# Order of the Bw transpose relative to the W3 transposes, in PE, ACT and DVE and in the shared transpose-bank schedule

A Trainium2 kernel in raw Bass, reviewed for correctness before it was run.

## The reference

~~~python
import numpy as np
import jax
import jax.numpy as jnp
def _softmax(x, axis=-1):
    return jax.nn.softmax(x, axis=axis)
def _gelu(x):
    return jax.nn.gelu(x, approximate=True)
def _silu(x):
    return jax.nn.silu(x)
def _sigmoid(x):
    return jax.nn.sigmoid(x)
def _layernorm(x, axis=-1, eps=1e-05):
    m = jnp.mean(x, axis=axis, keepdims=True)
    v = jnp.var(x, axis=axis, keepdims=True)
    return (x - m) / jnp.sqrt(v + eps)
def _scatter_add(tgt, idx, src, axis=0):
    return tgt.at[idx].add(src)
def _segment_sum(src, seg, n):
    return jax.ops.segment_sum(src, seg, n)
kernel_name = 'mk_cond_resid_d4_seqx_r8_194fab'
def setup_inputs(seed: int=0):
    np.random.seed(seed)
    _w = jnp.asarray
    def _rec_inputs():
        import jax
        import jax.numpy as jnp
        _rk = jax.random.key(seed)
        x = -7.109e-05 + 0.9999 * jax.random.normal(jax.random.fold_in(_rk, 1), (8, 128, 512), jnp.float32)
        _lenS = 128 - jax.random.randint(jax.random.fold_in(_rk, 7), (8,), 0, max(1, 128 // 4) + 1, jnp.int32)
        _lenS2 = 128 - jax.random.randint(jax.random.fold_in(_rk, 8), (8,), 0, max(1, 128 // 4) + 1, jnp.int32)
        itok_B_0_15 = jax.random.randint(jax.random.fold_in(_rk, 11), (8,), 0, 16, jnp.int32)
        condB_coeff = 0.00219231 + 0.0100837 * jax.random.normal(jax.random.fold_in(_rk, 12), (8,), jnp.float32)
        itok_B_3_7 = jax.random.randint(jax.random.fold_in(_rk, 14), (8,), 3, 8, jnp.int32)
        itok_B_0_2 = jax.random.randint(jax.random.fold_in(_rk, 15), (8,), 0, 3, jnp.int32)
        _validS = jnp.arange(128)[None, :] < _lenS[:, None]
        _validS2 = jnp.arange(128)[None, :] < _lenS2[:, None]
        _causal = jnp.tril(jnp.ones((128, 128), dtype=bool))
        mask_Bx4096x4096_ik1 = jnp.where(jnp.ones((8, 512, 512), dtype=bool), 1, 0).astype(jnp.int32)
        return (x, itok_B_0_15, condB_coeff, itok_B_3_7, itok_B_0_2, mask_Bx4096x4096_ik1)
    x, itok_B_0_15, condB_coeff, itok_B_3_7, itok_B_0_2, mask_Bx4096x4096_ik1 = _rec_inputs()
    def _L0_cond_setup():
        import jax, jax.numpy as jnp
        import numpy as np
        SCALING = 16.0 / 16
        key = jax.random.key(seed)
        k1, k2, k3, k4, k5 = jax.random.split(key, 5)
        B, S, D_IN, D_OUT, R, N_ADPT = (8, 256, 512, 512, 16, 16)
        x = jax.random.normal(k1, (B, S, D_IN), dtype=jnp.float32)
        adapter_indices = jax.random.randint(k2, (B,), 0, N_ADPT, dtype=jnp.int32)
        W = jax.random.normal(k3, (D_IN, D_OUT), dtype=jnp.float32) * 0.02
        lora_A = jax.random.normal(k4, (N_ADPT, D_IN, R), dtype=jnp.float32) * 0.02
        lora_B = jax.random.normal(k5, (N_ADPT, R, D_OUT), dtype=jnp.float32) * 0.02
        return {'x': x, 'adapter_indices': adapter_indices, 'W': W, 'lora_A': lora_A, 'lora_B': lora_B}
    _L0_cond_all = _L0_cond_setup()
    _L0_cond_in = {k: v for k, v in _L0_cond_all.items() if k in ('W', 'lora_A', 'lora_B')}
    del _L0_cond_all
    def _L1_cond_setup():
        import jax, jax.numpy as jnp
        import numpy as np
        B, S, D_IN, D_OUT = (4, 64, 512, 512)
        key = jax.random.key(seed)
        k1, k2, k3, k4, k5 = jax.random.split(key, 5)
        hidden_states = jax.random.normal(k1, (B, S, D_IN), dtype=jnp.float32)
        W = jax.random.normal(k2, (D_OUT, D_IN), dtype=jnp.float32) * 0.02
        b = jax.random.normal(k3, (D_OUT,), dtype=jnp.float32) * 0.02
        coeff = jax.random.normal(k4, (B,), dtype=jnp.float32) * 0.01
        mask = jax.random.randint(k5, (B, D_IN, D_OUT), 0, 2, dtype=jnp.int32)
        return {'hidden_states': hidden_states, 'W': W, 'b': b, 'coeff': coeff, 'mask': mask}
    _L1_cond_all = _L1_cond_setup()
    _L1_cond_in = {k: v for k, v in _L1_cond_all.items() if k in ('W', 'b')}
    del _L1_cond_all
    def _L2_cond_setup():
        import jax, jax.numpy as jnp
        import numpy as np
        RANK = 16
        ALPHA = 16.0
        SCALING = ALPHA / RANK
        N_ADAPTERS = 8
        IN_F = 512
        OUT_F = 512
        BATCH = 4
        SEQ = 256
        key = jax.random.key(seed)
        kx, ka, kb, ki = jax.random.split(key, 4)
        x = jax.random.normal(kx, (BATCH, SEQ, IN_F), dtype=jnp.float32)
        A = jax.random.normal(ka, (N_ADAPTERS, OUT_F, RANK), dtype=jnp.float32) * 0.02
        B = jax.random.normal(kb, (N_ADAPTERS, RANK, IN_F), dtype=jnp.float32) * 0.02
        adapter_ids = jax.random.randint(ki, (BATCH,), 0, N_ADAPTERS, dtype=jnp.int32)
        return {'x': x, 'A': A, 'B': B, 'adapter_ids': adapter_ids}
    _L2_cond_all = _L2_cond_setup()
    _L2_cond_in = {k: v for k, v in _L2_cond_all.items() if k in ('A', 'B')}
    del _L2_cond_all
    def _L3_cond_setup():
        import jax, jax.numpy as jnp
        import numpy as np
        B, S, D_IN, D_OUT = (4, 256, 512, 512)
        R, NUM_LABELERS = (32, 5)
        LORA_SCALING = 16 / 32
        key = jax.random.key(seed)
        k1, k2, k3, k4, k5 = jax.random.split(key, 5)
        x = jax.random.normal(k1, (B, S, D_IN), dtype=jnp.float32)
        labeler_index = jax.random.randint(k2, (B,), 0, NUM_LABELERS, dtype=jnp.int64)
        W = jax.random.normal(k3, (D_OUT, D_IN), dtype=jnp.float32) * 0.02
        lora_A = jax.random.normal(k4, (NUM_LABELERS, D_IN, R), dtype=jnp.float32) * 0.02
        lora_B_w = jax.random.normal(k5, (D_OUT, R), dtype=jnp.float32) * 0.02
        return {'x': x, 'labeler_index': labeler_index, 'W': W, 'lora_A': lora_A, 'lora_B_w': lora_B_w}
    _L3_cond_all = _L3_cond_setup()
    _L3_cond_in = {k: v for k, v in _L3_cond_all.items() if k in ('W', 'lora_A', 'lora_B_w')}
    del _L3_cond_all
    return {'x': x, 'itok_B_0_15': itok_B_0_15, 'condB_coeff': condB_coeff, 'itok_B_3_7': itok_B_3_7, 'itok_B_0_2': itok_B_0_2, 'mask_Bx4096x4096_ik1': mask_Bx4096x4096_ik1, 'L0_cond_W': _L0_cond_in['W'], 'L0_cond_lora_A': _L0_cond_in['lora_A'], 'L0_cond_lora_B': _L0_cond_in['lora_B'], 'L1_cond_W': _L1_cond_in['W'], 'L1_cond_b': _L1_cond_in['b'], 'L2_cond_A': _L2_cond_in['A'], 'L2_cond_B': _L2_cond_in['B'], 'L3_cond_W': _L3_cond_in['W'], 'L3_cond_lora_A': _L3_cond_in['lora_A'], 'L3_cond_lora_B_w': _L3_cond_in['lora_B_w']}
def reference(x, itok_B_0_15, condB_coeff, itok_B_3_7, itok_B_0_2, mask_Bx4096x4096_ik1, L0_cond_W, L0_cond_lora_A, L0_cond_lora_B, L1_cond_W, L1_cond_b, L2_cond_A, L2_cond_B, L3_cond_W, L3_cond_lora_A, L3_cond_lora_B_w):
    import jax
    import jax.numpy as jnp
    def _L0_cond_ref(x, adapter_indices, W, lora_A, lora_B):
        import jax, jax.numpy as jnp
        import numpy as np
        SCALING = 16.0 / 16
        base_out = jnp.einsum('bsi,io->bso', x, W)
        A = lora_A[adapter_indices]
        Bm = lora_B[adapter_indices]
        xr = jnp.einsum('bsi,bir->bsr', x, A)
        lora_out = jnp.einsum('bsr,bro->bso', xr, Bm)
        return base_out + lora_out * SCALING
    def _L1_cond_ref(hidden_states, W, b, coeff, mask):
        import jax, jax.numpy as jnp
        import numpy as np
        B, S, D_IN, D_OUT = (4, 64, 512, 512)
        output = jnp.einsum('bsi,oi->bso', hidden_states, W) + b
        sign = (2 * mask - 1).astype(hidden_states.dtype)
        diff = jnp.einsum('bsi,bio->bso', hidden_states, sign)
        return output + diff * coeff[:, None, None]
    def _L2_cond_ref(x, A, B, adapter_ids):
        import jax, jax.numpy as jnp
        import numpy as np
        RANK = 16
        ALPHA = 16.0
        SCALING = ALPHA / RANK
        N_ADAPTERS = 8
        IN_F = 512
        OUT_F = 512
        BATCH = 4
        SEQ = 256
        B_sel = B[adapter_ids]
        A_sel = A[adapter_ids]
        Bx = jnp.einsum('bni,bri->bnr', x, B_sel)
        out = jnp.einsum('bnr,bor->bno', Bx, A_sel)
        return out * SCALING
    def _L3_cond_ref(x, labeler_index, W, lora_A, lora_B_w):
        import jax, jax.numpy as jnp
        import numpy as np
        B, S, D_IN, D_OUT = (4, 256, 512, 512)
        R, NUM_LABELERS = (32, 5)
        LORA_SCALING = 16 / 32
        base = jnp.einsum('bsi,oi->bso', x, W)
        labelers_A = lora_A[labeler_index]
        low = jnp.einsum('bsi,bir->bsr', x, labelers_A)
        delta = jnp.einsum('bsr,or->bso', low, lora_B_w) * LORA_SCALING
        return base + delta
    x = x + _L0_cond_ref(x, itok_B_0_15, L0_cond_W, L0_cond_lora_A, L0_cond_lora_B)
    x = x + _L1_cond_ref(x, L1_cond_W, L1_cond_b, condB_coeff, mask_Bx4096x4096_ik1)
    x = x + _L2_cond_ref(x, L2_cond_A, L2_cond_B, itok_B_3_7)
    x = x + _L3_cond_ref(x, itok_B_0_2, L3_cond_W, L3_cond_lora_A, L3_cond_lora_B_w)
    return x
_drawn_inputs = setup_inputs
def setup_inputs(seed=0):
    import zlib
    import numpy as np
    out = dict(_drawn_inputs(seed))
    spreads = {}
    factors = {'L1_cond_b': 3.687, 'L3_cond_lora_A': 2.709, 'L3_cond_lora_B_w': 2.677}
    for name, (base, spread) in spreads.items():
        noise = np.random.default_rng([zlib.crc32(name.encode()), seed]).standard_normal(out[name].shape)
        drawn = base * np.exp(spread * noise) if base else spread * noise
        out[name] = jnp.asarray(drawn.astype(out[name].dtype))
    for name, factor in factors.items():
        out[name] = (out[name] * factor).astype(out[name].dtype)
    return out
~~~

## The kernel before

This version failed with a data race:

~~~text
RaceCondition: Single-core race (core 0)
WRITE(x2_nat) without proper synchronization with prior op WRITE(x2_nat) which is Pool instruction #18, but this WRITE is only synchronized with Pool instructions through #15.
Prior Instruction I-438 :  PL TensorCopy wait:S[in_bw]>=16 out=[dt.float32@x2_nat_set:[[1024, 128], [128, 4], [1, 32]]] in=[dt.float32@x2_nat_set+512:[[1024, 128], [1, 128]]]  update:S[bw_ok]++1
Current Instruction I-901 : DVE TensorTensor wait:S[l1_full]>=1 out=[dt.float32@x2_nat_set:[[1024, 128], [1, 512]]] in=[dt.float32@p_l1_set:[[512, 128], [1, 512]], dt.float32@bias_bc_set:[[512, 128], [1, 512]]] op=AluOpType.add  update:S[x2_ok]++1
~~~

~~~python
from contextlib import ExitStack
import concourse.bass as bass
from concourse import mybir
F32 = mybir.dt.float32
F32R = mybir.dt.float32r
I32 = mybir.dt.int32
ALU = mybir.AluOpType
ACT = mybir.ActivationFunctionType
def build(nc, x, idx0, coeff, idx2, idx3, mask, W0, A0, B0, W1, bias, A2, B2, W3, A3, Bw, out):
    P = 128
    NB, S, D = x.shape
    C = D // P
    PAIRS = NB // 2
    R0 = A0.shape[2]
    R2 = A2.shape[2]
    R3 = A3.shape[2]
    HALF = P // 2
    assert S == P and R0 == 16 and R2 == 16 and R3 == 32 and NB * R2 == P
    ctx = ExitStack()
    with ctx:
        def sb(name, shape, dt=F32):
            return ctx.enter_context(nc.sbuf_tensor(name, shape, dt))
        def ps(name, shape):
            return ctx.enter_context(nc.psum_tensor(name, shape, F32))
        def sem(name):
            return ctx.enter_context(nc.semaphore(name))
        def f32(ap):
            return ap.bitcast(F32)
        x_nat = sb("x_nat", [P, 2, 2, D])
        stage_a = sb("stage_a", [P, C, D])
        stage_b = sb("stage_b", [P, C, D])
        w0_hi, w0_lo = sb("w0_hi", [P, C, D], F32R), sb("w0_lo", [P, C, D], F32R)
        w1_t = sb("w1_t", [P, C, D])
        w3_hi, w3_lo = sb("w3_hi", [P, C, D], F32R), sb("w3_lo", [P, C, D], F32R)
        xt_hi, xt_lo = sb("xt_hi", [P, C, 2 * P], F32R), sb("xt_lo", [P, C, 2 * P], F32R)
        pair_a = sb("pair_a_hi", [P, C, 2 * P], F32R), sb("pair_a_lo", [P, C, 2 * P], F32R)
        pair_b = sb("pair_b_hi", [P, C, 2 * P], F32R), sb("pair_b_lo", [P, C, 2 * P], F32R)
        def x1_of(p):
            return pair_b if p == 0 else pair_a
        def xt_of(p):
            if p == 1:
                return m_hi[:, 1, :, 0:2 * P], m_lo[:, 1, :, 0:2 * P]
            return xt_hi[:], xt_lo[:]
        def x2_of(p):
            return pair_a if p == PAIRS - 1 else pair_b
        x2_nat = sb("x2_nat", [P, 2, D])
        mix = sb("mix", [P, 2, C, D])
        m_hi, m_lo = sb("m_hi", [P, 2, C, D], F32R), sb("m_lo", [P, 2, C, D], F32R)
        a0 = sb("a0", [P, C, NB, R0])
        b2 = sb("b2", [P, D])
        a3 = sb("a3", [P, C, NB * R3])
        a0_st = sb("a0_st", [P, C, NB, 2, 2, R0], F32R)
        b0 = sb("b0", [P, D])
        b0_hi, b0_lo = sb("b0_hi", [P, 2, D], F32R), sb("b0_lo", [P, 2, D], F32R)
        xr = sb("xr", [P, 2 * P], F32R)
        xr_st = sb("xr_st", [P, 2 * P], F32R)
        a2_hi, a2_lo = sb("a2_hi", [P, C, P], F32R), sb("a2_lo", [P, C, P], F32R)
        d_hi, d_lo = sb("d_hi", [P, C, NB, HALF], F32R), sb("d_lo", [P, C, NB, HALF], F32R)
        uw_st = sb("uw_st", [P, 2, P], F32R)
        bw_t = sb("bw_t", [P, D])
        h_t = sb("h_t", [P, 2, P])
        same = sb("same", [P, 2, P])
        g_hl = sb("g_hl", [P, 2, D], F32R)
        up = sb("up", [P, 2, 2, D], F32R)
        ident = sb("ident", [P, P])
        bias_bc = sb("bias_bc", [P, D])
        c_bc = sb("c_bc", [P, NB])
        c_two = sb("c_two", [P, NB])
        c_neg = sb("c_neg", [P, NB])
        lo_row = sb("lo_row", [P, 1])
        idx_sb = sb("idx_sb", [1, 3, NB], I32)
        a2 = a0[:].rearrange("p c b r -> p c (b r)")
        bw_nat = x2_nat[:, 1, 0:C * R3].rearrange("p (q r) -> p q r", q=C)
        bw_rep = x2_nat[:, 0, :].rearrange("p (q n) -> p q n", q=C)
        p_tr = [ps(f"p_tr{i}", [P, D]) for i in range(2)]
        p_l0 = ps("p_l0", [P, C, 2 * P])
        p_l1 = ps("p_l1", [P, D])
        p_dn = ps("p_dn", [P, 2, 2 * P])
        p_out = [ps(f"p_out{i}", [P, D]) for i in range(2)]
        in_idx0, in_idx, bw_ok = sem("in_idx0"), sem("in_idx"), sem("bw_ok")
        in_small, in_bw = sem("in_small"), sem("in_bw")
        in_x = [sem(f"in_x{i}") for i in range(2)]
        in_w0 = [sem(f"in_w0{c}") for c in range(C)]
        in_w1, in_w3 = sem("in_w1"), sem("in_w3")
        in_mask = [sem(f"in_mask{i}") for i in range(2)]
        in_a0_first, in_a0 = sem("in_a0_first"), sem("in_a0")
        in_b0 = sem("in_b0")
        in_a2, in_b2, in_a3, in_up, in_upc = (sem(n) for n in ("in_a2", "in_b2", "in_a3", "in_up", "in_upc"))
        stored = [sem(f"stored{i}") for i in range(C)]
        stored_last = sem("stored_last")
        ident_ok, const_ok, zero_ok, fill_ok = sem("ident_ok"), sem("const_ok"), sem("zero_ok"), sem("fill_ok")
        w0_diag, w0h_ok, w0l_ok = sem("w0_diag"), sem("w0h_ok"), sem("w0l_ok")
        tr_full, tr_act, tr_dve = sem("tr_full"), sem("tr_act"), sem("tr_dve")
        a0h_ok, a0l_ok = sem("a0h_ok"), sem("a0l_ok")
        b0h_ok, b0l_ok = sem("b0h_ok"), sem("b0l_ok")
        dn0_full, xr_ok, xrst_ok = sem("dn0_full"), sem("xr_ok"), sem("xrst_ok")
        l0_full, x1h_ok, x1l_ok = sem("l0_full"), sem("x1h_ok"), sem("x1l_ok")
        mix_ok, mh_ok, ml_ok = sem("mix_ok"), sem("mh_ok"), sem("ml_ok")
        l1_full, x2_ok = sem("l1_full"), sem("x2_ok")
        dn2_full, uwh_ok, uwl_ok = sem("dn2_full"), sem("uwh_ok"), sem("uwl_ok")
        out_full, out_ok = sem("out_full"), sem("out_ok")
        adapt_h, adapt_l = sem("adapt_h"), sem("adapt_l")
        ht_full, ht_ok, g_full, gh_ok, gl_ok = (sem(n) for n in ("ht_full", "ht_ok", "g_full", "gh_ok", "gl_ok"))
        upc_h, upc_l = sem("upc_h"), sem("upc_l")
        USES = [("x", b) for b in range(4)] + [("w1", c) for c in range(C)]
        USES += [("w3", c) for c in range(C)] + [("bw", 0)]
        for p in range(PAIRS):
            USES += [("x2", 2 * p), ("x2", 2 * p + 1)]
            if p + 2 < PAIRS:
                USES += [("x", 2 * p + 4), ("x", 2 * p + 5)]
            if p == 0:
                USES += [("b2", 0)]
        BOTH = ("x", "x2", "b2", "w3")
        def use(kind, i):
            return USES.index((kind, i))
        def dve_reads(n):
            return sum(k in BOTH for k, _ in USES[:n + 1])
        block = ctx.enter_context(nc.Block())
        def sample_indices(engine, t, last):
            _, regs = nc.values_load_multi_w_load_instructions(
                idx_sb[0:1, t, :], engines=[engine], min_val=0, max_val=last)
            return regs
        @block.sync
        def _(sp):
            def load_x(p):
                if p >= 2:
                    sp.wait_ge(tr_full, use("x", 2 * (p - 2) + 1) + 1)
                sp.dma_start(x_nat[:, p % 2], x[2 * p:2 * p + 2].rearrange("b t d -> t b d")).then_inc(in_x[p % 2], 16)
            def load_mask(b):
                if b >= 2:
                    sp.wait_ge(ml_ok, 2 * (b - 1))
                sp.dma_start(mix[:, b % 2].bitcast(I32), mask[b].rearrange("(c p) o -> p c o", p=P)).then_inc(in_mask[b % 2], 16)
            sp.dma_start(idx_sb[0:1, 0, :], idx0.rearrange("(a n) -> a n", a=1)).then_inc(in_idx0, 16)
            load_x(0)
            for c in range(C):
                sp.dma_start(stage_a[:, c], W0[c * P:(c + 1) * P]).then_inc(in_w0[c], 16)
            load_x(1)
            sp.wait_ge(in_idx0, 16)
            i0 = sample_indices(mybir.EngineType.SP, 0, A0.shape[0] - 1)
            for b in range(NB):
                sp.dma_start(a0[:, :, b, :], A0[bass.ds(i0[b], 1)].rearrange("a (c p) r -> p (a c) r", p=P)).then_inc(
                    in_a0_first if b < 2 else in_a0, 16)
            sp.dma_start(stage_b[:], W1.rearrange("(q p) i -> p q i", p=P)).then_inc(in_w1, 16)
            load_mask(0)
            load_mask(1)
            sp.wait_ge(w0l_ok, C)
            sp.dma_start(stage_a[:], W3.rearrange("(q p) i -> p q i", p=P)).then_inc(in_w3, 16)
            sp.wait_ge(in_idx, 32)
            i2 = sample_indices(mybir.EngineType.SP, 1, A2.shape[0] - 1)
            for b in range(NB):
                sp.dma_start(b2[b * R2:(b + 1) * R2, :], B2[bass.ds(i2[b], 1)].rearrange("a r i -> (a r) i")).then_inc(in_b2, 16)
            load_mask(2)
            sp.wait_ge(a0l_ok, 4)
            for b in range(NB):
                sp.dma_start(a2[:, :, b * R2:(b + 1) * R2], A2[bass.ds(i2[b], 1)].rearrange("a (k p) r -> p (a k) r", p=P)).then_inc(in_a2, 16)
            load_x(2)
            load_mask(3)
            load_x(3)
            for b in range(4, NB):
                load_mask(b)
            for b in (NB - 2, NB - 1):
                sp.wait_ge(out_ok, b + 1)
                sp.dma_start(out[b], stage_b[:, b % C]).then_inc(stored_last, 16)
            for i in range(C):
                sp.wait_ge(stored[i], 16 * len(range(i, NB - 2, C)))
            sp.wait_ge(stored_last, 32)
        @block.gpsimd
        def _(pool):
            pool.memset(ident[:], 0.0).then_inc(zero_ok, 1)
            pool.wait_ge(zero_ok, 1)
            pool.affine_select(out=ident[:], in_=ident[:], compare_op=ALU.not_equal, fill=1.0, base=0,
                               pattern=[[-1, P]], channel_multiplier=1).then_inc(ident_ok, 1)
            pool.wait_ge(in_idx0, 16)
            i0 = sample_indices(mybir.EngineType.Pool, 0, B0.shape[0] - 1)
            def load_b0(p):
                if p >= 1:
                    pool.wait_ge(b0l_ok, p)
                for s in range(2):
                    pool.dma_start(b0[s * HALF:(s + 1) * HALF],
                                   B0[bass.ds(i0[2 * p + s], 1)].to_broadcast([4, R0, D])).then_inc(in_b0, 16)
            load_b0(0)
            pool.memset(f32(xr_st[:]), 0.0).then_inc(const_ok, 1)
            pool.memset(lo_row[:], 0.0).then_inc(const_ok, 1)
            pool.wait_ge(const_ok, 2)
            for s in range(2):
                pool.memset(lo_row[s * HALF + 32:s * HALF + 64], -1.0).then_inc(const_ok, 1)
            pool.wait_ge(in_small, 32)
            pool.wait_ge(const_ok, 4)
            pool.tensor_scalar(c_two[:], c_bc[:], 2.0, None, ALU.mult).then_inc(const_ok, 1)
            pool.tensor_scalar(c_neg[:], c_bc[:], -1.0, None, ALU.mult).then_inc(const_ok, 1)
            load_b0(1)
            pool.wait_ge(in_bw, 16)
            for k in range(4):
                pool.tensor_copy(bw_rep[:, :, k * R3:(k + 1) * R3], bw_nat).then_inc(bw_ok, 1)
            pool.wait_ge(in_idx, 32)
            i3 = sample_indices(mybir.EngineType.Pool, 2, A3.shape[0] - 1)
            for b in range(NB):
                pool.dma_start(a3[:, :, b * R3:(b + 1) * R3], A3[bass.ds(i3[b], 1)].rearrange("a (k p) r -> p (a k) r", p=P)).then_inc(in_a3, 16)
            pool.memset(same[:], 1.0).then_inc(zero_ok, 1)
            pool.memset(f32(d_hi[:]), 0.0).then_inc(zero_ok, 1)
            pool.memset(f32(d_lo[:]), 0.0).then_inc(zero_ok, 1)
            pool.memset(f32(up[:]), 0.0).then_inc(zero_ok, 1)
            pool.wait_ge(zero_ok, 5)
            for step, side in enumerate((1, -1)):
                for g in range(2):
                    pool.affine_select(out=same[:, g, :].rearrange("p (b r) -> p b r", r=R2),
                                       in_=same[:, g, :].rearrange("p (b r) -> p b r", r=R2),
                                       compare_op=ALU.is_ge, fill=0.0,
                                       base=side * 4 * g * R3 + (R3 - 1 if side < 0 else 0),
                                       pattern=[[-side * R3, NB], [0, R2]],
                                       channel_multiplier=side).then_inc(fill_ok, 1)
                if step == 0:
                    pool.wait_ge(fill_ok, 2)
            def load_up(p):
                if p >= 1:
                    pool.wait_ge(out_full, 2 * p)
                for s in range(2):
                    b = 2 * p + s
                    for h in range(2):
                        pool.dma_start(f32(up[h * HALF:h * HALF + R2, s]),
                                       f32(g_hl[b * R2:(b + 1) * R2, :, :])).then_inc(in_up, 16)
            load_b0(2)
            pool.wait_ge(gl_ok, 1)
            load_up(0)
            load_b0(3)
            for p in range(1, PAIRS):
                load_up(p)
                for b in (2 * p - 2, 2 * p - 1):
                    pool.wait_ge(out_ok, b + 1)
                    pool.dma_start(out[b], stage_b[:, b % C]).then_inc(stored[b % C], 16)
        @block.scalar
        def _(act):
            def cp(o, i, **kw):
                return nc.scalar.activation(o, i, ACT.Copy, **kw)
            def transposed_hi(kind, b, dst):
                n = use(kind, b)
                act.wait_ge(tr_full, n + 1)
                s = b % 2
                cp(dst[:, :, s * P:(s + 1) * P], p_tr[n % 2][:].rearrange("p (c t) -> p c t", c=C)).then_inc(tr_act, 1)
            def x1_high(p, h):
                act.wait_ge(l0_full, 2 * p + h + 1)
                cp(x1_of(p)[0][:, 2 * h:2 * h + 2, :], p_l0[:, 2 * h:2 * h + 2, :]).then_inc(x1h_ok, 1)
            def b0_high(p):
                act.wait_ge(in_b0, 32 * (p + 1))
                if p >= 2:
                    act.wait_ge(l0_full, 2 * (p - 1))
                cp(b0_hi[:, p % 2], b0[:]).then_inc(b0h_ok, 1)
            def a0_high(b, n):
                for rep in range(2):
                    cp(a0_st[:, :, b:b + n, rep, 0, :], a0[:, :, b:b + n, :]).then_inc(a0h_ok, 1)
            def xr_high(p):
                act.wait_ge(dn0_full, p + 1)
                if p >= 1:
                    act.wait_ge(xrst_ok, 2 * p)
                cp(xr[:], p_dn[:, 0]).then_inc(xr_ok, 1)
            def m_high(b, halves=(0, 1)):
                for h in halves:
                    act.wait_ge(mix_ok, 2 * b + h + 1)
                    if b == 1:
                        act.wait_ge(l0_full, 4)
                    if b >= 2:
                        act.wait_ge(l1_full, b - 1)
                    at = slice(2 * h, 2 * h + 2)
                    nc.scalar.activation(m_hi[:, b % 2, at], mix[:, b % 2, at], ACT.Identity,
                                         bias=c_neg[:, b:b + 1]).then_inc(mh_ok, 1)
            def uw_high(b):
                s = b % 2
                act.wait_ge(dn2_full, b // 2 + 1)
                rows = slice(s * HALF, (s + 1) * HALF)
                cp(uw_st[rows, s, :], p_dn[rows, 1, s * P:(s + 1) * P]).then_inc(uwh_ok, 1)
            def out_copy(b):
                act.wait_ge(out_full, b + 1)
                if b >= C:
                    act.wait_ge(stored[b % C], 16 * (b // C))
                cp(stage_b[:, b % C], p_out[b % 2][:]).then_inc(out_ok, 1)
            def adapters_high():
                act.wait_ge(in_a3, 16 * NB)
                act.wait_ge(zero_ok, 5)
                cp(d_hi[:, :, :, 32:64].rearrange("p c b r -> p (c b) r"),
                   a3[:].rearrange("p c (b r) -> p (c b) r", r=R3)).then_inc(adapt_h, 1)
                act.wait_ge(in_a2, 16 * NB)
                cp(a2_hi[:], a2).then_inc(adapt_h, 1)
                n = use("b2", 0)
                act.wait_ge(tr_full, n + 1)
                cp(d_hi[:, :, :, 0:R2].rearrange("p c b r -> p (c b) r"),
                   p_tr[n % 2][:].rearrange("p (c b r) -> p (c b) r", c=C, r=R2)).then_inc(tr_act, 1)
            def g_high():
                act.wait_ge(g_full, 1)
                cp(g_hl[:, 0], p_out[0][:]).then_inc(gh_ok, 1)
            def weights_out(kind, c, dst):
                n = use(kind, c)
                act.wait_ge(tr_full, n + 1)
                cp(dst[:, c], p_tr[n % 2][:]).then_inc(tr_act, 1)
            transposed_hi("x", 0, xt_of(0)[0])
            act.dma_start(c_bc[:], coeff.rearrange("(a n) -> a n", a=1).to_broadcast([P, NB])).then_inc(in_small, 16)
            transposed_hi("x", 1, xt_of(0)[0])
            for i, t in ((1, idx2), (2, idx3)):
                act.dma_start(idx_sb[0:1, i, :], t.rearrange("(a n) -> a n", a=1)).then_inc(in_idx, 16)
            for c in range(C):
                act.wait_ge(w0_diag, c + 1)
                cp(w0_hi[:, c], stage_a[:, c]).then_inc(w0h_ok, 1)
            act.wait_ge(in_a0_first, 32)
            a0_high(0, 2)
            transposed_hi("x", 2, xt_of(1)[0])
            b0_high(0)
            transposed_hi("x", 3, xt_of(1)[0])
            xr_high(0)
            act.dma_start(bw_nat, Bw.rearrange("(q p) r -> p q r", p=P)).then_inc(in_bw, 16)
            act.dma_start(bias_bc[:], bias.rearrange("(a n) -> a n", a=1).to_broadcast([P, D])).then_inc(in_small, 16)
            act.wait_ge(in_a0, 16 * (NB - 2))
            a0_high(2, NB - 2)
            x1_high(0, 0)
            weights_out("w1", 0, w1_t)
            weights_out("w1", 1, w1_t)
            x1_high(0, 1)
            b0_high(1)
            xr_high(1)
            weights_out("w1", 2, w1_t)
            weights_out("w1", 3, w1_t)
            act.wait_ge(const_ok, 6)
            m_high(0)
            x1_high(1, 0)
            x1_high(1, 1)
            for c in range(2):
                weights_out("w3", c, w3_hi)
            m_high(1)
            for c in range(2, C):
                weights_out("w3", c, w3_hi)
            act.wait_ge(tr_full, use("bw", 0) + 1)
            cp(bw_t[:], p_tr[use("bw", 0) % 2][:], scale=0.5).then_inc(tr_act, 1)
            for p in range(PAIRS):
                last = p == PAIRS - 1
                if 1 <= p and not last:
                    b0_high(p + 1)
                    if p == 1:
                        g_high()
                    uw_high(2 * p - 2)
                    uw_high(2 * p - 1)
                    m_high(2 * p + 2)
                    xr_high(p + 1)
                    m_high(2 * p + 3)
                    x1_high(p + 1, 0)
                    x1_high(p + 1, 1)
                elif last:
                    uw_high(2 * p - 2)
                    uw_high(2 * p - 1)
                if p >= 1:
                    out_copy(2 * p - 2)
                    if not last:
                        out_copy(2 * p - 1)
                transposed_hi("x2", 2 * p, x2_of(p)[0])
                transposed_hi("x2", 2 * p + 1, x2_of(p)[0])
                if last:
                    out_copy(2 * p - 1)
                if p + 2 < PAIRS:
                    transposed_hi("x", 2 * p + 4, xt_hi)
                    transposed_hi("x", 2 * p + 5, xt_hi)
                if p == 0:
                    m_high(2)
                    adapters_high()
                    rows = slice(32, 64)
                    cp(up[rows, 0, 0], bw_t[rows, :]).then_inc(upc_h, 1)
                    m_high(3)
                    act.wait_ge(upc_l, 1)
                    for h, s in ((0, 1), (1, 0), (1, 1)):
                        act.dma_start(f32(up[h * HALF + 32:h * HALF + 64, s]), f32(up[rows, 0])).then_inc(in_upc, 16)
            uw_high(NB - 2)
            uw_high(NB - 1)
            out_copy(NB - 2)
            out_copy(NB - 1)
        @block.vector
        def _(dve):
            def lo(o, full, hi):
                return nc.vector.tensor_tensor(o, full, f32(hi), ALU.subtract)
            def transposed_lo(kind, b, hi, dst):
                n = use(kind, b)
                dve.wait_ge(tr_act, n + 1)
                cols = slice((b % 2) * P, (b % 2 + 1) * P)
                lo(dst[:, :, cols], p_tr[n % 2][:].rearrange("p (c t) -> p c t", c=C), hi[:, :, cols]).then_inc(tr_dve, 1)
            def x1_low(p, h):
                dve.wait_ge(x1h_ok, 2 * p + h + 1)
                at = slice(2 * h, 2 * h + 2)
                hi, low = x1_of(p)
                lo(low[:, at], p_l0[:, at], hi[:, at]).then_inc(x1l_ok, 1)
            def b0_low(p):
                dve.wait_ge(b0h_ok, p + 1)
                lo(b0_lo[:, p % 2], b0[:], b0_hi[:, p % 2]).then_inc(b0l_ok, 1)
            def xr_stack(p):
                dve.wait_ge(xr_ok, p + 1)
                for s in range(2):
                    rows, cols = slice(s * HALF, (s + 1) * HALF), slice(s * P, (s + 1) * P)
                    nc.vector.scalar_tensor_tensor(xr_st[rows, cols], f32(xr[rows, cols]), lo_row[rows, 0:1],
                                                   p_dn[rows, 0, cols], ALU.mult, ALU.add).then_inc(xrst_ok, 1)
            def mix_weights(b):
                dve.wait_ge(in_mask[b % 2], 16 * (b // 2 + 1))
                for h in range(2):
                    at = slice(2 * h, 2 * h + 2)
                    nc.vector.scalar_tensor_tensor(mix[:, b % 2, at], mix[:, b % 2, at].bitcast(I32), c_two[:, b:b + 1],
                                                   w1_t[:, at], ALU.mult, ALU.add).then_inc(mix_ok, 1)
            def m_low(b, halves=(0, 1)):
                for h in halves:
                    dve.wait_ge(mh_ok, 2 * b + h + 1)
                    at = slice(2 * h, 2 * h + 2)
                    nc.vector.scalar_tensor_tensor(m_lo[:, b % 2, at], mix[:, b % 2, at], c_neg[:, b:b + 1],
                                                   f32(m_hi[:, b % 2, at]), ALU.add, ALU.subtract).then_inc(ml_ok, 1)
            def x2_bias(b):
                dve.wait_ge(l1_full, b + 1)
                nc.vector.tensor_tensor(x2_nat[:, b % 2], p_l1[:], bias_bc[:], ALU.add).then_inc(x2_ok, 1)
            def uw_low(b):
                s = b % 2
                dve.wait_ge(uwh_ok, b + 1)
                rows, other = slice(s * HALF, (s + 1) * HALF), slice((1 - s) * HALF, (2 - s) * HALF)
                lo(uw_st[other, s, :], p_dn[rows, 1, s * P:(s + 1) * P], uw_st[rows, s, :]).then_inc(uwl_ok, 1)
            def adapters_low():
                dve.wait_ge(adapt_h, 1)
                lo(d_lo[:, :, :, 32:64].rearrange("p c b r -> p (c b) r"),
                   a3[:].rearrange("p c (b r) -> p (c b) r", r=R3),
                   d_hi[:, :, :, 32:64].rearrange("p c b r -> p (c b) r")).then_inc(adapt_l, 1)
                dve.wait_ge(adapt_h, 2)
                lo(a2_lo[:], a2, a2_hi[:]).then_inc(adapt_l, 1)
                n = use("b2", 0)
                dve.wait_ge(tr_act, n + 1)
                lo(d_lo[:, :, :, 0:R2].rearrange("p c b r -> p (c b) r"),
                   p_tr[n % 2][:].rearrange("p (c b r) -> p (c b) r", c=C, r=R2),
                   d_hi[:, :, :, 0:R2].rearrange("p c b r -> p (c b) r")).then_inc(tr_dve, 1)
                dve.wait_ge(ht_full, 1)
                dve.wait_ge(fill_ok, 4)
                nc.vector.tensor_tensor(h_t[:].rearrange("p g n -> p (g n)"), p_out[1][:, 0:2 * P],
                                        same[:].rearrange("p g n -> p (g n)"), ALU.mult).then_inc(ht_ok, 1)
            def g_low():
                dve.wait_ge(gh_ok, 1)
                lo(g_hl[:, 1], p_out[0][:], g_hl[:, 0]).then_inc(gl_ok, 1)
            def w3_low(c):
                n = use("w3", c)
                dve.wait_ge(tr_act, n + 1)
                lo(w3_lo[:, c], p_tr[n % 2][:], w3_hi[:, c]).then_inc(tr_dve, 1)
            def w0_identity(c):
                dve.wait_ge(in_w0[c], 16)
                at = stage_a[:, c, c * P:(c + 1) * P]
                nc.vector.tensor_tensor(at, at, ident[:], ALU.add).then_inc(w0_diag, 1)
            def w0_low(c):
                dve.wait_ge(w0h_ok, c + 1)
                lo(w0_lo[:, c], stage_a[:, c], w0_hi[:, c]).then_inc(w0l_ok, 1)
            def a0_low(b, n, done):
                for rep in range(2):
                    dve.wait_ge(a0h_ok, done + rep + 1)
                    lo(a0_st[:, :, b:b + n, rep, 1, :], a0[:, :, b:b + n, :],
                       a0_st[:, :, b:b + n, rep, 0, :]).then_inc(a0l_ok, 1)
            dve.wait_ge(ident_ok, 1)
            transposed_lo("x", 0, *xt_of(0))
            transposed_lo("x", 1, *xt_of(0))
            w0_identity(0)
            w0_identity(1)
            w0_low(0)
            w0_identity(2)
            w0_low(1)
            w0_identity(3)
            w0_low(2)
            w0_low(3)
            a0_low(0, 2, 0)
            transposed_lo("x", 2, *xt_of(1))
            b0_low(0)
            transposed_lo("x", 3, *xt_of(1))
            dve.wait_ge(const_ok, 4)
            xr_stack(0)
            a0_low(2, NB - 2, 2)
            x1_low(0, 0)
            x1_low(0, 1)
            b0_low(1)
            xr_stack(1)
            dve.wait_ge(tr_act, use("w1", C - 1) + 1)
            dve.wait_ge(const_ok, 6)
            mix_weights(0)
            m_low(0)
            x1_low(1, 0)
            x1_low(1, 1)
            mix_weights(1)
            dve.wait_ge(in_small, 32)
            for c in range(2):
                w3_low(c)
            m_low(1)
            x2_bias(0)
            for c in range(2, C):
                w3_low(c)
            x2_bias(1)
            for p in range(PAIRS):
                last = p == PAIRS - 1
                if 1 <= p and not last:
                    b0_low(p + 1)
                    x2_bias(2 * p)
                    if p == 1:
                        g_low()
                    mix_weights(2 * p + 2)
                    uw_low(2 * p - 2)
                    uw_low(2 * p - 1)
                    x2_bias(2 * p + 1)
                    xr_stack(p + 1)
                    m_low(2 * p + 2)
                    mix_weights(2 * p + 3)
                    m_low(2 * p + 3)
                    x1_low(p + 1, 0)
                    x1_low(p + 1, 1)
                elif last:
                    x2_bias(2 * p)
                    uw_low(2 * p - 2)
                    uw_low(2 * p - 1)
                    x2_bias(2 * p + 1)
                transposed_lo("x2", 2 * p, *x2_of(p))
                transposed_lo("x2", 2 * p + 1, *x2_of(p))
                if p + 2 < PAIRS:
                    transposed_lo("x", 2 * p + 4, xt_hi, xt_lo)
                    transposed_lo("x", 2 * p + 5, xt_hi, xt_lo)
                if p == 0:
                    mix_weights(2)
                    m_low(2)
                    adapters_low()
                    dve.wait_ge(upc_h, 1)
                    lo(up[32:64, 0, 1], bw_t[32:64, :], up[32:64, 0, 0]).then_inc(upc_l, 1)
                    mix_weights(3)
                    m_low(3)
            uw_low(NB - 2)
            uw_low(NB - 1)
        @block.tensor
        def _(pe):
            mm = nc.tensor.matmul
            def bank_free(n):
                if n >= 2:
                    pe.wait_ge(tr_act, n - 1)
                    if dve_reads(n - 2):
                        pe.wait_ge(tr_dve, dve_reads(n - 2))
            def transpose4(kind, i, blocks):
                n = use(kind, i)
                bank_free(n)
                for c in range(C):
                    t = nc.tensor.transpose(p_tr[n % 2][:, c * P:(c + 1) * P], blocks(c), ident[:])
                t.then_inc(tr_full, 1)
            def transpose_weights(kind, i, src):
                n = use(kind, i)
                bank_free(n)
                for c in range(C):
                    nc.tensor.transpose(p_tr[n % 2][:, c * P:(c + 1) * P], src[:, c, i * P:(i + 1) * P], ident[:])
                mm(p_tr[n % 2][:, i * P:(i + 1) * P], ident[:], ident[:], start=False, stop=True,
                   skip_group_check=True).then_inc(tr_full, 1)
            def transpose_x(b):
                pe.wait_ge(in_x[b // 2 % 2], 16 * (b // 4 + 1))
                transpose4("x", b, lambda c: x_nat[:, b // 2 % 2, b % 2, c * P:(c + 1) * P])
            def transpose_x2(b):
                pe.wait_ge(x2_ok, b + 1)
                transpose4("x2", b, lambda c: x2_nat[:, b % 2, c * P:(c + 1) * P])
            def down0(p):
                pe.wait_ge(tr_act, use("x", 2 * p + 1) + 1)
                pe.wait_ge(tr_dve, dve_reads(use("x", 2 * p + 1)))
                pe.wait_ge(a0l_ok, 2 if p == 0 else 4)
                if p >= 1:
                    pe.wait_ge(xrst_ok, 2 * p)
                if p >= 2:
                    pe.wait_ge(uwl_ok, 2 * (p - 1))
                for c in range(C):
                    w = a0_st[:, c, 2 * p:2 * p + 2].rearrange("p b e h r -> p (b e h r)")
                    mm(p_dn[:, 0], w, xt_of(p)[0][:, c], start=(c == 0), stop=False)
                    t = mm(p_dn[:, 0], w, xt_of(p)[1][:, c], start=False, stop=(c == C - 1))
                t.then_inc(dn0_full, 1)
            def layer0_main(p, q):
                if p >= 1 and q % 2 == 0:
                    pe.wait_ge(x1l_ok, 2 * (p - 1) + q // 2 + 1)
                x_hi, x_lo = xt_of(p)
                o = slice(q * P, (q + 1) * P)
                for c in range(C):
                    if p == 0 and q == 0:
                        pe.wait_ge(w0l_ok, c + 1)
                    mm(p_l0[:, q], w0_hi[:, c, o], x_hi[:, c], start=(c == 0), stop=False)
                    mm(p_l0[:, q], w0_hi[:, c, o], x_lo[:, c], start=False, stop=False)
                    mm(p_l0[:, q], w0_lo[:, c, o], x_hi[:, c], start=False, stop=False)
            def layer0_side(p, q):
                if q == 0:
                    pe.wait_ge(xrst_ok, 2 * p + 2)
                    pe.wait_ge(b0l_ok, p + 1)
                o = slice(q * P, (q + 1) * P)
                mm(p_l0[:, q], b0_hi[:, p % 2, o], xr_st[:], start=False, stop=False)
                t = mm(p_l0[:, q], b0_lo[:, p % 2, o], xr_st[:], start=False, stop=True)
                if q % 2:
                    t.then_inc(l0_full, 1)
            def layer0(p):
                for q in range(C):
                    layer0_main(p, q)
                    layer0_side(p, q)
            def layer1(b):
                pe.wait_ge(x1l_ok, 2 * (b // 2) + 2)
                if b >= 1:
                    pe.wait_ge(x2_ok, b)
                tok = slice((b % 2) * P, (b % 2 + 1) * P)
                x1_hi, x1_lo = x1_of(b // 2)
                for c in range(C):
                    if c % 2 == 0:
                        pe.wait_ge(ml_ok, 2 * b + c // 2 + 1)
                    mm(p_l1[:], x1_hi[:, c, tok], m_hi[:, b % 2, c], start=(c == 0), stop=False)
                    mm(p_l1[:], x1_hi[:, c, tok], m_lo[:, b % 2, c], start=False, stop=False)
                    t = mm(p_l1[:], x1_lo[:, c, tok], m_hi[:, b % 2, c], start=False, stop=(c == C - 1))
                t.then_inc(l1_full, 1)
            def down2(p):
                pe.wait_ge(tr_act, use("x2", 2 * p + 1) + 1)
                pe.wait_ge(tr_dve, dve_reads(use("x2", 2 * p + 1)))
                if p == 0:
                    pe.wait_ge(tr_dve, dve_reads(use("b2", 0)))
                    pe.wait_ge(adapt_l, 2)
                else:
                    pe.wait_ge(uwl_ok, 2 * p)
                pe.wait_ge(xrst_ok, 2 * min(p + 2, PAIRS))
                x2_hi, x2_lo = x2_of(p)
                for c in range(C):
                    wh = d_hi[:, c, 2 * p:2 * p + 2].rearrange("p b r -> p (b r)")
                    wl = d_lo[:, c, 2 * p:2 * p + 2].rearrange("p b r -> p (b r)")
                    mm(p_dn[:, 1], wh, x2_hi[:, c], start=(c == 0), stop=False)
                    mm(p_dn[:, 1], wh, x2_lo[:, c], start=False, stop=False)
                    t = mm(p_dn[:, 1], wl, x2_hi[:, c], start=False, stop=(c == C - 1))
                t.then_inc(dn2_full, 1)
            def layer23(b):
                s = b % 2
                tok = slice(s * P, (s + 1) * P)
                po = p_out[b % 2]
                x2_hi, x2_lo = x2_of(b // 2)
                if b == 0:
                    pe.wait_ge(tr_dve, dve_reads(use("w3", C - 1)))
                    pe.wait_ge(gl_ok, 1)
                if b >= 2:
                    pe.wait_ge(out_ok, b - 1)
                for c in range(C):
                    mm(po[:], x2_hi[:, c, tok], w3_hi[:, c], start=(c == 0), stop=False)
                    mm(po[:], x2_hi[:, c, tok], w3_lo[:, c], start=False, stop=False)
                    mm(po[:], x2_lo[:, c, tok], w3_hi[:, c], start=False, stop=False)
                pe.wait_ge(uwl_ok, b + 1)
                pe.wait_ge(in_up, 64 * (b // 2 + 1))
                if b == 0:
                    pe.wait_ge(in_upc, 48)
                mm(po[:], uw_st[:, s], up[:, s, 0], start=False, stop=False)
                mm(po[:], uw_st[:, s], up[:, s, 1], start=False, stop=True).then_inc(out_full, 1)
            def adapters():
                pe.wait_ge(in_b2, 16 * NB)
                transpose4("b2", 0, lambda c: b2[:, c * P:(c + 1) * P])
                pe.wait_ge(in_a2, 16 * NB)
                pe.wait_ge(in_a3, 16 * NB)
                for g in range(2):
                    for k in range(C):
                        t = mm(p_out[1][:, g * P:(g + 1) * P], a3[:, k, g * P:(g + 1) * P], a2[:, k, :],
                               start=(k == 0), stop=(k == C - 1))
                t.then_inc(ht_full, 1)
            def up_projection():
                pe.wait_ge(adapt_l, 2)
                pe.wait_ge(tr_dve, dve_reads(use("w3", C - 1)))
                for k in range(C):
                    mm(p_out[0][:], a2_hi[:, k], w3_hi[:, k], start=(k == 0), stop=False)
                    mm(p_out[0][:], a2_hi[:, k], w3_lo[:, k], start=False, stop=False)
                    mm(p_out[0][:], a2_lo[:, k], w3_hi[:, k], start=False, stop=False)
                pe.wait_ge(ht_ok, 1)
                pe.wait_ge(tr_act, use("bw", 0) + 1)
                for g in range(2):
                    t = mm(p_out[0][:], h_t[:, g], bw_t[:], start=False, stop=(g == 1))
                t.then_inc(g_full, 1)
            pe.wait_ge(ident_ok, 1)
            transpose_x(0)
            transpose_x(1)
            layer0_main(0, 0)
            layer0_main(0, 2)
            transpose_x(2)
            transpose_x(3)
            down0(0)
            layer0_side(0, 0)
            layer0_main(0, 1)
            layer0_side(0, 1)
            layer0_side(0, 2)
            layer0_main(0, 3)
            layer0_side(0, 3)
            pe.wait_ge(in_w1, 16)
            transpose_weights("w1", 0, stage_b)
            transpose_weights("w1", 1, stage_b)
            down0(1)
            layer0_main(1, 0)
            layer0_side(1, 0)
            transpose_weights("w1", 2, stage_b)
            layer0_main(1, 1)
            layer0_side(1, 1)
            transpose_weights("w1", 3, stage_b)
            for q in (2, 3):
                layer0_main(1, q)
                layer0_side(1, q)
            for p in range(PAIRS):
                if p == 0:
                    pe.wait_ge(in_w3, 16)
                    transpose_weights("w3", 0, stage_a)
                    transpose_weights("w3", 1, stage_a)
                layer1(2 * p)
                if p == 0:
                    transpose_weights("w3", 2, stage_a)
                    transpose_weights("w3", 3, stage_a)
                    pe.wait_ge(bw_ok, 4)
                    transpose4("bw", 0, lambda c: bw_rep[:, c, :])
                if p == 1:
                    up_projection()
                if p >= 1:
                    down2(p - 1)
                layer1(2 * p + 1)
                if p >= 1 and p + 1 < PAIRS:
                    down0(p + 1)
                    layer0(p + 1)
                if p >= 1:
                    layer23(2 * p - 2)
                    if p + 1 < PAIRS:
                        layer23(2 * p - 1)
                transpose_x2(2 * p)
                transpose_x2(2 * p + 1)
                if p == PAIRS - 1:
                    layer23(2 * p - 1)
                if p + 2 < PAIRS:
                    transpose_x(2 * p + 4)
                    transpose_x(2 * p + 5)
                if p == 0:
                    adapters()
            down2(PAIRS - 1)
            layer23(NB - 2)
            layer23(NB - 1)
_INS = ["x", "itok_B_0_15", "condB_coeff", "itok_B_3_7", "itok_B_0_2", "mask_Bx4096x4096_ik1",
        "L0_cond_W", "L0_cond_lora_A", "L0_cond_lora_B", "L1_cond_W", "L1_cond_b",
        "L2_cond_A", "L2_cond_B", "L3_cond_W", "L3_cond_lora_A", "L3_cond_lora_B_w"]
def kernel(**inputs):
    import numpy as _np
    import concourse.bacc as _bacc
    from concourse import mybir as _mybir
    from concourse.bass_utils import run_bass_kernel_spmd as _run
    nc = _bacc.Bacc("TRN2", target_bir_lowering=False, num_devices=1)
    arrays, args = {}, []
    for name in _INS:
        a = _np.ascontiguousarray(inputs[name])
        arrays[f"in_{name}_dram"] = a
        args.append(nc.dram_tensor(f"in_{name}_dram", a.shape, _mybir.dt.from_np(a.dtype), kind="ExternalInput").ap())
    shape = inputs["x"].shape
    args.append(nc.dram_tensor("out_0_dram", shape, _mybir.dt.float32, kind="ExternalOutput").ap())
    build(nc, *args)
    r = _run(nc, [arrays], core_ids=[0])
    return r.results[0]["out_0_dram"]
~~~

## The change

The replicated Bw tile borrows `x2_nat` as scratch until PE has transposed it, and the same buffer later takes the layer-1 output. The change moves the Bw transpose ahead of the W3 transposes and of the first `layer1`, so that the scratch is used up before DVE writes x2. `USES`, the ACT evacuation order and the PE issue order move together. DVE also gets an explicit wait on `tr_full` before `x2_bias(0)`.

~~~diff
--- before.py
+++ after.py
@@ -102,9 +102,9 @@
         adapt_h, adapt_l = sem("adapt_h"), sem("adapt_l")
         ht_full, ht_ok, g_full, gh_ok, gl_ok = (sem(n) for n in ("ht_full", "ht_ok", "g_full", "gh_ok", "gl_ok"))
         upc_h, upc_l = sem("upc_h"), sem("upc_l")
         USES = [("x", b) for b in range(4)] + [("w1", c) for c in range(C)]
-        USES += [("w3", c) for c in range(C)] + [("bw", 0)]
+        USES += [("bw", 0)] + [("w3", c) for c in range(C)]
         for p in range(PAIRS):
             USES += [("x2", 2 * p), ("x2", 2 * p + 1)]
             if p + 2 < PAIRS:
                 USES += [("x", 2 * p + 4), ("x", 2 * p + 5)]
@@ -320,15 +320,15 @@
             act.wait_ge(const_ok, 6)
             m_high(0)
             x1_high(1, 0)
             x1_high(1, 1)
+            act.wait_ge(tr_full, use("bw", 0) + 1)
+            cp(bw_t[:], p_tr[use("bw", 0) % 2][:], scale=0.5).then_inc(tr_act, 1)
             for c in range(2):
                 weights_out("w3", c, w3_hi)
             m_high(1)
             for c in range(2, C):
                 weights_out("w3", c, w3_hi)
-            act.wait_ge(tr_full, use("bw", 0) + 1)
-            cp(bw_t[:], p_tr[use("bw", 0) % 2][:], scale=0.5).then_inc(tr_act, 1)
             for p in range(PAIRS):
                 last = p == PAIRS - 1
                 if 1 <= p and not last:
                     b0_high(p + 1)
@@ -478,8 +478,9 @@
             dve.wait_ge(in_small, 32)
             for c in range(2):
                 w3_low(c)
             m_low(1)
+            dve.wait_ge(tr_full, use("bw", 0) + 1)
             x2_bias(0)
             for c in range(2, C):
                 w3_low(c)
             x2_bias(1)
@@ -684,17 +685,17 @@
                 layer0_main(1, q)
                 layer0_side(1, q)
             for p in range(PAIRS):
                 if p == 0:
+                    pe.wait_ge(bw_ok, 4)
+                    transpose4("bw", 0, lambda c: bw_rep[:, c, :])
                     pe.wait_ge(in_w3, 16)
                     transpose_weights("w3", 0, stage_a)
                     transpose_weights("w3", 1, stage_a)
                 layer1(2 * p)
                 if p == 0:
                     transpose_weights("w3", 2, stage_a)
                     transpose_weights("w3", 3, stage_a)
-                    pe.wait_ge(bw_ok, 4)
-                    transpose4("bw", 0, lambda c: bw_rep[:, c, :])
                 if p == 1:
                     up_projection()
                 if p >= 1:
                     down2(p - 1)
~~~

## The check

The check is the build for the chip, then a run in the instruction-level simulator with its race detector on. The run must end, and the outputs must be finite and agree with the reference within bounds. The ways it can end:

A. it passes
B. a data race: two accesses to the same memory (SBUF, PSUM or DRAM) that nothing orders, a PSUM bank conflict among them
C. a semaphore race: a wait that different increments can meet, or an increment or clear that is not ordered with a wait and can change what the wait sees
D. deadlock or hang: instructions wait on each other for ever, whether the build finds the cycle, the simulator stops, or the run times out
E. NaN or inf turns up in an output or on the way
F. wrong values: finite, but they differ from the reference by more than the check allows
G. a read of memory that was never written or still holds another tile's data, or an access out of bounds
H. the build refuses the kernel: no space, an operand or instruction that the hardware rules do not allow, or a check of the builder such as low-precision accumulation
I. the chip stops the program with an error

## The review, before the run

**x2_nat, the buffer that raced.** The ACT-queue DMA writes `bw_nat` (row 1), and Pool waits `in_bw` 16. Four Pool copies write `bw_rep` (row 0), each adding 1 to `bw_ok`. PE now runs `pe.wait_ge(bw_ok, 4)` and the Bw transposes before `layer1(0)`. DVE waits `tr_full` >= `use("bw", 0) + 1` = 9 before `x2_bias(0)`.

Only PE increments `tr_full`, and it does so in `USES` order, so the ninth increment is the Bw transpose. The chain DMA, Pool (all four copies), PE read, DVE write is closed for both rows. It is closed twice: `w3_low(0)` already waits `tr_act` >= 10, which implies the Bw evacuation.

**Order of uses.** The new indices are x 0–3, w1 4–7, bw 8, w3 9–12, x2 13–14, x 15–16 and b2 17. PE issues in that order. ACT evacuates in that order: w1 0–3, bw, w3 0–1, `m_high(1)`, w3 2–3. DVE skips w1 and bw, and `dve_reads` counts it that way. Indices from 13 on, their bank parity and their DVE counts are unchanged.

**p_tr banks, by `bank_free`:**
- n=8, bank 0: `tr_act` >= 7 and `tr_dve` >= 4. The last user, n=6, is evacuated.
- n=9, bank 1: `tr_act` >= 8 and `tr_dve` >= 4.
- n=10, bank 0: `tr_act` >= 9, the bw copy. No DVE read of bw is needed.
- n=11, bank 1: `tr_act` >= 10 and `tr_dve` >= 5, which is `w3_low(0)`.
- n=12, bank 0: `tr_act` >= 11 and `tr_dve` >= 6.
- n=13, bank 1: `tr_act` >= 12 and `tr_dve` >= 7, which is `w3_low(2)`.

DVE reads a bank only after `tr_act` for that use, so ACT and DVE do not meet in one bank.

**Deadlock.** PE now blocks on `bw_ok` before w3. Pool reaches its copies after `in_small` 32, `b0l_ok` 1 and `in_bw` 16. Those come from ACT DMAs, the last of them issued after `xr_high(0)`, and from `b0_low(0)`. None depends on the PE pair loop.

ACT waits for bw after `x1_high(1, 1)`, and PE has by then finished `layer0` of pair 1. DVE reaches `w3_low` after `m_low(0)`, so `layer1(0)` gets `ml_ok` 1 and 2. `layer1(1)` needs `x2_ok` 1, and the `x2_bias(0)` that provides it needs, besides what DVE waits for before it, only `l1_full` 1 and `tr_full` 9. No cycle.

**bw_t.** `up_projection` waits `tr_act` >= `use("bw", 0) + 1`, now 9, exactly the Bw copy. The ACT and DVE `up` copies run later, and `upc_h` orders the DVE read. w3 stays covered by `tr_dve` >= 8.

**Later reuse:**
- `pair_a`/`pair_b`: each new write follows a PE increment issued after the last reader.
- `m_hi[:, 1]` as xt(1): `m_high(1)` waits `l0_full` 4.
- `mix`: the mask reload waits `ml_ok` 2(b-1).
- `a2` over `a0`: `a0l_ok` 4 matches four increments.
- `p_dn`: the `xrst_ok` and `uwl_ok` waits separate `down0` from `down2`. The unordered `uw_high(1)` and `uw_low(0)` touch different quadrants.
- `up`: 64 per pair on `in_up`, reloaded after `out_full` 2p.
- `stage_b` and `stored`: totals 32, 32, 16, 16, plus 32 on `stored_last`.

**Space.** Allocations are unchanged. About 212.7 kB per partition is tight, but this layout already built.

**Least trusted place.** `transpose_weights` adds the identity with `start=False` after four transposes into one bank. If each transpose clears the bank's written-bits, as the Trainium skill's PSUM page says of `first_mm`, blocks 0–2 would be overwritten rather than added to. The transpose's flag is not visible here. This code is untouched and the earlier failure stopped before values were compared, so it remains the main residual risk. The reordering itself does not alter arithmetic.

Chances: A 82%, B 5%, C 1%, D 2%, E 1%, F 7%, G 1%, H 1%, I 0%.

Forecast: A.

## The result

The version gave wrong values.

~~~text
output 0 (8, 128, 512): relative error 2.265e-01 (under 2e-2 is asked for); farthest at (1, 41, 169): 7.465319633483887 for 11.857695579528809
~~~

## The repair

A later version passed the same check. Against the failing version:

~~~diff
--- before.py
+++ after.py
@@ -78,7 +78,7 @@
         p_dn = ps("p_dn", [P, 2, 2 * P])
         p_out = [ps(f"p_out{i}", [P, D]) for i in range(2)]
         in_idx0, in_idx, bw_ok = sem("in_idx0"), sem("in_idx"), sem("bw_ok")
-        in_small, in_bw = sem("in_small"), sem("in_bw")
+        in_coeff, in_bias, in_bw = sem("in_coeff"), sem("in_bias"), sem("in_bw")
         in_x = [sem(f"in_x{i}") for i in range(2)]
         in_w0 = [sem(f"in_w0{c}") for c in range(C)]
         in_w1, in_w3 = sem("in_w1"), sem("in_w3")
@@ -184,7 +184,7 @@
             pool.wait_ge(const_ok, 2)
             for s in range(2):
                 pool.memset(lo_row[s * HALF + 32:s * HALF + 64], -1.0).then_inc(const_ok, 1)
-            pool.wait_ge(in_small, 32)
+            pool.wait_ge(in_coeff, 16)
             pool.wait_ge(const_ok, 4)
             pool.tensor_scalar(c_two[:], c_bc[:], 2.0, None, ALU.mult).then_inc(const_ok, 1)
             pool.tensor_scalar(c_neg[:], c_bc[:], -1.0, None, ALU.mult).then_inc(const_ok, 1)
@@ -292,7 +292,7 @@
                 act.wait_ge(tr_full, n + 1)
                 cp(dst[:, c], p_tr[n % 2][:]).then_inc(tr_act, 1)
             transposed_hi("x", 0, xt_of(0)[0])
-            act.dma_start(c_bc[:], coeff.rearrange("(a n) -> a n", a=1).to_broadcast([P, NB])).then_inc(in_small, 16)
+            act.dma_start(c_bc[:], coeff.rearrange("(a n) -> a n", a=1).to_broadcast([P, NB])).then_inc(in_coeff, 16)
             transposed_hi("x", 1, xt_of(0)[0])
             for i, t in ((1, idx2), (2, idx3)):
                 act.dma_start(idx_sb[0:1, i, :], t.rearrange("(a n) -> a n", a=1)).then_inc(in_idx, 16)
@@ -306,7 +306,7 @@
             transposed_hi("x", 3, xt_of(1)[0])
             xr_high(0)
             act.dma_start(bw_nat, Bw.rearrange("(q p) r -> p q r", p=P)).then_inc(in_bw, 16)
-            act.dma_start(bias_bc[:], bias.rearrange("(a n) -> a n", a=1).to_broadcast([P, D])).then_inc(in_small, 16)
+            act.dma_start(bias_bc[:], bias.rearrange("(a n) -> a n", a=1).to_broadcast([P, D])).then_inc(in_bias, 16)
             act.wait_ge(in_a0, 16 * (NB - 2))
             a0_high(2, NB - 2)
             x1_high(0, 0)
@@ -475,7 +475,7 @@
             x1_low(1, 0)
             x1_low(1, 1)
             mix_weights(1)
-            dve.wait_ge(in_small, 32)
+            dve.wait_ge(in_bias, 16)
             for c in range(2):
                 w3_low(c)
             m_low(1)
@@ -539,9 +539,13 @@
                 n = use(kind, i)
                 bank_free(n)
                 for c in range(C):
-                    nc.tensor.transpose(p_tr[n % 2][:, c * P:(c + 1) * P], src[:, c, i * P:(i + 1) * P], ident[:])
-                mm(p_tr[n % 2][:, i * P:(i + 1) * P], ident[:], ident[:], start=False, stop=True,
-                   skip_group_check=True).then_inc(tr_full, 1)
+                    o, w = p_tr[n % 2][:, c * P:(c + 1) * P], src[:, c, i * P:(i + 1) * P]
+                    if c == i:
+                        mm(o, w, ident[:], start=True, stop=False)
+                        t = mm(o, ident[:], ident[:], start=False, stop=True)
+                    else:
+                        t = nc.tensor.transpose(o, w, ident[:])
+                t.then_inc(tr_full, 1)
             def transpose_x(b):
                 pe.wait_ge(in_x[b // 2 % 2], 16 * (b // 4 + 1))
                 transpose4("x", b, lambda c: x_nat[:, b // 2 % 2, b % 2, c * P:(c + 1) * P])
~~~

## Which parts matter

Each of these was run through the same check:

- only the part of the repair at lines 542 to 544 (from `nc.tensor.transpose(p_tr[n % 2][:, c * P:(c + 1) * P], src[:, c, i * P`) of the failing version: passed the check

## Why

**The fault** is in `transpose_weights`, which the change did not touch. It transposes four 128-column blocks into one 2 KiB PSUM bank and then tries to add the identity to the diagonal block:

`nc.tensor.transpose(p_tr[n % 2][:, c * P:(c + 1) * P], src[:, c, i * P:(i + 1) * P], ident[:])`
`mm(p_tr[n % 2][:, i * P:(i + 1) * P], ident[:], ident[:], start=False, stop=True,`

The identity is the residual term of layers 1 and 3, folded into the weights. A `start=False` matmul adds only where the written-bit is set and overwrites where it is clear. A write that starts a group clears the bits of its whole bank, not only of its own columns, on every quadrant it writes.

**Order of events for one call, taking each transpose as starting a group:**
1. Block 0 is transposed.
2. The transpose of block 1 clears the bank's bits, block 0's included. The data stay.
3. The same happens at blocks 2 and 3, so at most block 3 is still marked.
4. The identity matmul goes into block `i`. For `i` = 0, 1 or 2 the bits are clear, so it replaces the transposed weights with a bare identity.

So at least three of the four diagonal blocks of W1 and of W3 are lost. The residual survives and the off-diagonal blocks are right, so the output is finite and plausible but wrong. `mix_weights` reads `w1_t`. `layer23` and `up_projection` read `w3_hi` and `w3_lo`. The farthest element is in column 169, inside output block 1 (columns 128 to 255), which is one of the lost blocks.

**What the change did.** The version before stopped at the race on `x2_nat`, so its values were never compared. This run got as far as the comparison and reports no race. The Bw reordering did its work and let the older fault show.

**The repair.** The decisive part is in `transpose_weights`. For `c == i` it issues `mm(o, w, ident[:], start=True, stop=False)` and directly afterwards `t = mm(o, ident[:], ident[:], start=False, stop=True)`. Nothing writes the bank between the two, so block `i`'s bits are still set and the identity is added. Later transposes clear bits, but the finished sum stays as data. This part alone passed the check. It cures the fault, and `skip_group_check=True` is no longer needed.

The split of `in_small` into `in_coeff` and `in_bias` has nothing to do with the wrong values, because the part passed without it. Both old waiters waited for the full 32 of two DMAs.

**Not settled.** The flag inside `nc.tensor.transpose` is not printed. Whether block 3 was added correctly or also overwritten is open, because the repair replaces the transpose in all four diagonal blocks. The figure 2.265e-01 is not derived here, and the formula behind it is not shown.

## On a chip

It would very likely do the same harm on a chip: the Trainium skill's PSUM page says that a group-starting matmul clears the bits of the whole 2 KiB bank on the quadrants it writes, and that a later matmul without that flag overwrites there, with wrong numbers and no error. This rests on that page and on the transposes starting a group, a flag the code shown does not print; no chip run is shown.

## The review in hindsight

The review named the place and the mechanism but chose another letter. It wrote that if each transpose clears the written-bits, "blocks 0–2 would be overwritten rather than added to", and gave F 7%.

The review stopped short at "The transpose's flag is not visible here. This code is untouched and the earlier failure stopped before values were compared, so it remains the main residual risk." Those sentences are true, since a run that stopped at a race says nothing in favour of the arithmetic. The error was to leave the flag open and still give F only 7%. The next sentence, "The reordering itself does not alter arithmetic", is true, but it judges the change and not the version.

The hidden flag could have been inferred from the code. `transpose4` writes fp32 blocks into `p_tr[n % 2]` again at n = 0 and n = 2, with nothing in between to reset that bank. The PSUM page says an fp32 transpose sets the bits and a matmul without the flag adds where they are set. If an fp32 transpose follows the rule for matmuls, one that did not start a group would add the blocks of sample 2 onto those of sample 0. For the x path to work each transpose has to start afresh, and then blocks 0 to 2 are unmarked when the identity arrives. `skip_group_check=True` on that matmul was a second reason to work it out.

The accounts of `x2_nat`, of the bank order and of the deadlock risk agree with a run that reached the comparison.

## What to carry to other kernels

When several results share one PSUM bank, list every write to the bank in issue order and mark which of them start a group. Between a write and the matmul that adds to it no other group may start in that bank on the same quadrants, because on a chip a start at other columns of the bank turns the add into an overwrite without an error. When the flag of a helper is hidden, infer it from places where the same bank is reused without a reset. After a version that stopped at a race, treat all of its arithmetic as untested, the untouched lines included.
